# A change to a kernel

A Trainium2 kernel in raw Bass. Each change is traced through the code before it is run; then its result is given, and at the end why.

## The inputs

From the reference program:

~~~python
kernel_name = 'mk_xattn_seq_d2_seqx_r4_763e9c'
~~~

The reference program's inputs, by name, type and shape:

~~~text
x: float32 [4, 1024, 256]
ctx_1024: float32 [4, 154, 256]
L0_xattn_Wq: float32 [256, 256]
L0_xattn_Wk: float32 [256, 256]
L0_xattn_Wv: float32 [256, 256]
L1_xattn_W_Q: float32 [256, 1024]
L1_xattn_W_K: float32 [256, 1024]
L1_xattn_W_V: float32 [256, 1024]
L1_xattn_W_O: float32 [1024, 256]
L1_xattn_ln_gamma: float32 [256]
L1_xattn_ln_beta: float32 [256]
~~~

## The kernel

This version passes the check below. Parts that the changes do not touch are left out, as marked.

~~~python
import concourse.bass as bass
from concourse import mybir
from contextlib import ExitStack
F32 = mybir.dt.float32
F32R = mybir.dt.float32r
ALU = mybir.AluOpType
ACT = mybir.ActivationFunctionType
AX = mybir.AxisListType
P = 128
B, S, J, D = 4, 1024, 154, 256
H, DK = 16, 64
KD = D // P
JT = J - P
TR = 32
JP = P + TR
JW = 192
CH = 512
NT = CH // P
NC = B * S // CH
G = 4
HG = H // G
NS = G * NT
PAIR = 2 * DK
EPS = 1e-5
MASKED = -1.0e9
ZEROED, BLANKED = 6, 5
BANKS = 3
PLACES = ("first", "mid", "last")
KV_STEPS = ((2, 5, 9, 13), (2, 6, 10, 14))
CTX_STEP, X_STEP = 0, 1
PROJECT_STEPS = (7, 8)
NORM_STEPS = (4, 5)
def step_jobs(c, s):
    own, prev, nxt = 0 <= c < NC, 1 <= c <= NC, -1 <= c < NC - 1
    second = c % 2 == 1
    b = c // 2
    at = {place: [] for place in PLACES}
    if nxt and second and s == 0:
        at["mid"].append(("values0", b + 1))
        at["last"].append(("mix0", b + 1))
    if nxt:
        for kind, start in (("turn_y", 4), ("attend0", 3), ("turn_p0", 2), ("scores0", 1)):
            t, between = divmod(s - start, 2)
            if 0 <= t < NT and not between:
                at["mid"].append((kind, c + 1, t))
    if s % 2 == 0:
        g, pair = divmod(s // 2 - 2, 2)
        if g >= 0 and own:
            at["first"].append(("attend", c, g, pair))
        if g < 0 and prev:
            at["first"].append(("attend", c - 1, G + g, pair))
    else:
        g, pair = divmod((s + 5) // 2, 2)
        if g < G and own:
            at["first"].append(("queries", c, g, pair))
        if g >= G and nxt:
            at["first"].append(("queries", c + 1, g - G, pair))
    for half in range(2):
        g, r = divmod(s - PROJECT_STEPS[half], NT)
        if r == 0 and g >= 0 and own:
            at["last"].append(("project", c, g, half))
        if r == 0 and g < 0 and prev:
            at["last"].append(("project", c - 1, g + G, half))
    if s in KV_STEPS[second]:
        g = KV_STEPS[second].index(s)
        if second and nxt:
            at["last"].append(("keys", b + 1, g))
        if not second and own:
            at["last"].append(("values", b, g))
    return at
SETUP_JOBS = [("fold0",)]
BY_DVE_ALONE = ("attend0", "project")
def number_jobs():
    order = list(SETUP_JOBS)
    for c in range(-1, NC + 1):
        for s in range(NS):
            at = step_jobs(c, s)
            order += [job for place in PLACES for job in at[place]]
    return ({job: k for k, job in enumerate(order)},
            {job: k for k, job in enumerate(j for j in order if j[0] not in BY_DVE_ALONE)})
JOB, ACT_JOB = number_jobs()
def bank_of(job):
    return JOB[job] % BANKS
class Period:
    def __init__(self, c0, i=None):
        self.c, self.i = c0, i
    def at(self, count):
        base = count(self.c)
        if self.i is None:
            return base
        rise = count(self.c + 2) - base
        assert count(self.c + 4) == base + 2 * rise
        return base + self.i * rise if rise else base
    def moved(self, job, c):
        by = c - self.c
        if not by:
            return job
        if job[0] in ("keys", "values", "values0", "mix0"):
            by //= 2
        return (job[0], job[1] + by) + job[2:]
    def done(self, job):
        return self.at(lambda c: JOB[self.moved(job, c)] + 1)
    def done_act(self, job):
        return self.at(lambda c: ACT_JOB[self.moved(job, c)] + 1)
    @property
    def own(self):
        return 0 <= self.c < NC
    @property
    def next(self):
        return -1 <= self.c < NC - 1
    def scored(self, s):
        if s + 2 < NS:
            return (self.c, s + 2) if self.own else None
        return (self.c + 1, s + 2 - NS) if self.next else None
    def summed(self, s):
        if s + 1 < NS:
            return (self.c, s + 1) if self.own else None
        return (self.c + 1, s + 1 - NS) if self.next else None
    def splits_weights(self, s):
        second = self.c % 2 == 1
        if s + 1 in KV_STEPS[second] and (self.next if second else self.own):
            return KV_STEPS[second].index(s + 1)
        return None
    def splits_ctx(self, s):
        return s == CTX_STEP and self.c % 2 == 1 and self.next
    def splits_x(self, s):
        return s == X_STEP and self.next
def kv_job_before(c, w):
    b = c // 2
    if c % 2 == 1:
        return ("keys", b + 1, w - 1) if w else ("values", b, G - 1)
    return ("values", b, w - 1) if w else ("keys", b, G - 1)
def run_periods(engine, period):
    period(Period(-1))
    period(Period(0))
    with engine.Fori(0, (NC - 2) // 2) as i:
        period(Period(1, i))
        period(Period(2, i))
    period(Period(NC - 1))
    period(Period(NC))
def cross_attention(nc, xT, x, ctxT, wq0T, wk0T, wv0, wq, wk, wv, wo, gamma, beta, out):
    es = ExitStack()
    with es:
        def sb(name, shape, dt=F32):
            return es.enter_context(nc.sbuf_tensor(name, shape, dt))
        def sem(name):
            return es.enter_context(nc.semaphore(name))
        def split(name, shape):
            return sb(name + "_hi", shape, F32R), sb(name + "_lo", shape, F32R)
        xT_raw = sb("xT_raw", [P, KD, CH])
        x_rows = sb("x_rows", [P, NT, D])
        ctx_raw = sb("ctx_raw", [P, KD, JW])
        wkv_raw = sb("wkv_raw", [P, 2, KD, D])
        gamma_b = sb("gamma_b", [P, D])
        beta_b = sb("beta_b", [P, D])
        xs = split("xs", [P, KD, CH])
        ctx = split("ctx", [P, KD, JW])
        ctx_tail = split("ctx_tail", [P, KD, HG, TR])
        wkv = split("wkv", [P, KD, D])
# ... lines 160 to 202 left out
        def raw_tail(k):
            return ctx_raw[:, k, P:JP].unsqueeze(1).broadcast_to([P, HG, TR])
        score_bank = [es.enter_context(nc.psum_tensor(f"scores{n}", [P, 512], F32)) for n in range(BANKS)]
        job_bank = [es.enter_context(nc.psum_tensor(f"job{n}", [P, 512], F32)) for n in range(BANKS)]
        turned_main = es.enter_context(nc.psum_tensor("turned_main", [P, 512], F32))
        turned_tail = es.enter_context(nc.psum_tensor("turned_tail", [P, 512], F32))
        small_in = sem("small_in")
        ctx_in = sem("ctx_in")
        xT_in = sem("xT_in")
        x_rows_in = sem("x_rows_in")
        wkv_in = [sem("wkv_in0"), sem("wkv_in1")]
# ... lines 214 to 222 left out
        ctx_hi = sem("ctx_hi")
        ctx_lo = sem("ctx_lo")
        x_hi = sem("x_hi")
        x_lo = sem("x_lo")
        wkv_hi = sem("wkv_hi")
        wkv_lo = sem("wkv_lo")
        filled = sem("filled")
        act_part = sem("act_part")
        emptied = sem("emptied")
# ... lines 232 to 259 left out
        def _(sp):
            def ahead(value):
                return value if isinstance(value, int) else sp.snap(value)
            def period(per):
                c, second = per.c, per.c % 2 == 1
                w = wk_v if second else wv_v
                loads_kv = per.next if second else per.own
                place = {}
                if per.next:
                    place["x"] = ahead(per.at(lambda c: c + 2) % NC)
                if second and per.next:
                    place["ctx"] = ahead(per.at(lambda c: (c + 1) // 2 + 1) % B)
                if c >= 1:
                    place["out"] = [ahead(per.at(lambda c: 2 * (c - 1) + half)) for half in range(2)]
                for s in range(NS):
                    if s == 0 and loads_kv:
                        for g in range(2):
                            if c >= 0:
                                sp.wait_ge(wkv_lo, per.at(lambda c: G * (c + 1) - 2 + g + 1))
                            sp.dma_start(wkv_raw[:, g, :, :], w[g]).then_inc(wkv_in[g], 16)
                    if s == CTX_STEP + 1 and second and per.next:
                        sp.wait_ge(ctx_lo, per.at(lambda c: (c + 1) // 2 + 1))
                        sp.dma_start(ctx_raw[:, :, 0:J], ctx_v[place["ctx"]]).then_inc(ctx_in, 16)
                    if s == X_STEP + 1 and per.next:
                        sp.wait_ge(x_lo, per.at(lambda c: c + 2))
                        sp.dma_start(xT_raw[:, :, :], xT_v[place["x"]]).then_inc(xT_in, 16)
                    if s == 11 and per.next:
                        sp.wait_ge(emptied, per.done(("attend0", c + 1, NT - 1)))
                        sp.dma_start(x_rows[:, :, :], x_v[place["x"]]).then_inc(x_rows_in, 16)
                    g = per.splits_weights(s)
                    if g is not None and g < 2:
                        sp.wait_ge(wkv_lo, per.at(lambda c: G * (c + 1) + g + 1))
                        sp.dma_start(wkv_raw[:, g, :, :], w[g + 2]).then_inc(wkv_in[g], 16)
                    for half in range(2):
                        if c >= 1 and s == NORM_STEPS[half] + 2:
                            sp.wait_ge(shifted, per.at(lambda c: 2 * (c - 1) + half + 1))
                            sp.dma_start(out_v[place["out"][half]],
                                         normed[:, half, :, :]).then_inc(normed_free[half], 16)
                    if c == -1 and s == 1:
                        sp.dma_start(wq_raw, wq.rearrange("(k p) n -> p k n", p=P)).then_inc(wq_in, 16)
                        sp.dma_start(wo_raw, wo.rearrange("(k p) n -> p k n", p=P)).then_inc(wo_in, 16)
                if c == -1:
                    sp.dma_start(gamma_b[:, :], gamma.partition_broadcast(P)).then_inc(affine_in, 16)
                    sp.dma_start(beta_b[:, :], beta.partition_broadcast(P)).then_inc(affine_in, 16)
            for dst, src in ((wk0_raw, wk0T), (wq0_raw, wq0T), (wv0_raw, wv0)):
                sp.dma_start(dst, src.rearrange("(k p) n -> p k n", p=P)).then_inc(small_in, 16)
            sp.wait_ge(zeroed, 1)
            sp.dma_start(ctx_raw[:, :, 0:J], ctx_v[0]).then_inc(ctx_in, 16)
            sp.dma_start(xT_raw[:, :, :], xT_v[0]).then_inc(xT_in, 16)
            sp.dma_start(x_rows[:, :, :], x_v[0]).then_inc(x_rows_in, 16)
            run_periods(sp, period)
            for half in range(2):
                sp.wait_ge(normed_free[half], 16 * NC + 1)
            sp.wait_ge(xT_in, 16 * (NC + 1))
            sp.wait_ge(x_rows_in, 16 * (NC + 1))
            sp.wait_ge(ctx_in, 16 * (B + 1))
        @block.gpsimd
        def _(pool):
            for half in range(2):
                pool.memset(normed[:, half, :, :], 0.0).then_inc(normed_free[half], 1)
            pool.memset(probs[:, :, :], 0.0).then_inc(blanked, 1)
            for blank in (*v_tail, *keys):
                pool.memset(blank[:, :, :].bitcast(F32), 0.0).then_inc(blanked, 1)
            pool.wait_ge(zeroed, 3)
            pool.affine_select(out=ident[:, :], in_=ident[:, :], compare_op=ALU.not_equal, fill=1.0,
                               base=0, pattern=[[-1, P]], channel_multiplier=1).then_inc(shaped, 1)
            for t in range(2):
                pool.affine_select(out=mask[:, t, :], in_=mask[:, t, :], compare_op=ALU.is_ge,
                                   fill=MASKED, base=t * P, pattern=[[-1, J]],
                                   channel_multiplier=1).then_inc(shaped, 1)
            def affine(per, half):
                k = per.at(lambda c: 2 * (c - 1) + half + 1)
                pool.wait_ge(centred, k)
                pool.tensor_tensor(normed[:, half, :, :], normed[:, half, :, :],
                                   gamma_b[:, :].unsqueeze(1).broadcast_to([P, 2, D]), ALU.mult)\
                    .then_inc(scaled, 1)
                pool.wait_ge(scaled, k)
                pool.tensor_tensor(normed[:, half, :, :], normed[:, half, :, :],
                                   beta_b[:, :].unsqueeze(1).broadcast_to([P, 2, D]), ALU.add)\
                    .then_inc(shifted, 1)
            def period(per):
                for s in range(NS):
                    at = per.summed(s)
                    if at:
                        c1, s1 = at
                        by = c1 - per.c
                        t = s1 % NT
                        pool.wait_ge(inv_ready, per.at(lambda c: NS * (c + by) + s1 + 1))
                        if c1 > 0 or s1 >= 2:
                            pool.wait_ge(turned, per.at(lambda c: NS * (c + by) + s1 - 1))
                        o = HG * P
                        for dst, first, keys_in in ((probs[:, s1 % 2, 0:o], 0, P), (probs[:, s1 % 2, o:], P, JT)):
                            dst = dst.rearrange("p (h j) -> p h j", h=HG)[:, :, 0:keys_in]
                            last = pool.tensor_tensor(
                                dst, exps[:, s1 % 2, :, first:first + keys_in],
                                inv_sums[:, t, :].unsqueeze(2).broadcast_to([P, HG, keys_in]), ALU.mult)
                        last.then_inc(probs_ready, 1)
                    for half in range(2):
                        if per.c >= 1 and s == NORM_STEPS[half]:
                            pool.wait_ge(var_ready, per.at(lambda c: 2 * (c - 1) + half + 1))
                            pool.tensor_tensor(rstd[:, half, :], var_eps[:, half, :], minus_half[:, :],
                                               ALU.pow).then_inc(rstd_ready, 1)
                        if per.c >= 1 and s == NORM_STEPS[half] + 1:
                            if per.c == 1 and half == 0:
                                pool.wait_ge(affine_in, 32)
                            affine(per, half)
            run_periods(pool, period)
        @block.scalar
        def _(act):
            def copy(dst, src, scale=1.0):
                return act.activation(dst, src, ACT.Copy, scale=scale)
            def job(per, job, bank):
                kind = job[0]
                if kind in BY_DVE_ALONE:
                    return
                if kind != "scores0":
                    act.wait_ge(filled, per.done(job))
                if kind == "fold0":
                    last = copy(fold[0][:, :, :], bank[:, :].rearrange("p (k n) -> p k n", k=KD), 1.0 / 16)
                elif kind == "mix0":
                    last = copy(mix[0][:, :, :], bank[:, 0:2 * JW].rearrange("p (k n) -> p k n", k=KD))
                elif kind == "values0":
                    copy(v0[0][:, :], bank[:, 0:D])
                    last = copy(v0_tail[0:TR, :], bank[0:TR, D:2 * D])
                elif kind == "scores0":
                    t = job[2]
                    act.wait_ge(max0_ready, per.at(lambda c: NT * (c + 1) + t + 1))
                    last = act.activation(exps0[:, t % 2, :], bank[:, 0:J], ACT.Exp,
                                          bias=neg_max0[:, t % 2:t % 2 + 1],
                                          accum_out=sums0[:, t % 2:t % 2 + 1])
                elif kind == "turn_p0":
                    last = copy(pt0[0][:, :], bank[:, 0:2 * P])
                elif kind == "turn_y":
                    t, par = job[2], job[1] % 2
                    last = copy(yT[0][:, par, :, t * P:(t + 1) * P],
                                bank[:, 0:2 * P].rearrange("p (k n) -> p k n", k=KD))
                elif kind == "queries":
                    last = copy(qT[0][:, job[2] % 2, job[3], :], bank[:, :])
                elif kind == "attend":
                    last = copy(cT[0][:, job[2] % 2, job[3], :], bank[:, :])
                elif kind == "values":
                    g = job[2]
                    copy(v_main[:, g * D:(g + 1) * D], bank[:, 0:D])
                    for q in range(HG):
                        o = (q % 2) * DK
                        last = copy(v_tail[0][q * TR:(q + 1) * TR, g, o:o + DK],
                                    bank[q * TR:(q + 1) * TR, D + q * DK:D + (q + 1) * DK])
                elif kind == "keys":
                    g = job[2]
                    src = bank[:, 0:2 * JW].rearrange("p (k n) -> p k n", k=2)
                    for a in range(2):
                        r = slice(a * DK, (a + 1) * DK)
                        last = copy(keys[0][r, 2 * g:2 * g + 2, a * J:(a + 1) * J], src[r, :, 0:J], 1.0 / 8)
                last.then_inc(act_part, 1)
            def jobs(per, s, place):
                for j in step_jobs(per.c, s)[place]:
                    job(per, j, job_bank[bank_of(j)])
            def period(per):
                for s in range(NS):
                    c, g, t = per.c, s // NT, s % NT
                    if c == -1 and s == 2:
                        act.wait_ge(blanked, BLANKED)
                    if c == -1 and s in (4, 12):
                        w, raw = (wq_s, wq_raw) if s == 4 else (wo_s, wo_raw)
                        act.wait_ge(wq_in if s == 4 else wo_in, 16)
                        copy(w[0][:, :, :].rearrange("p k n -> p (k n)"), raw).then_inc(setup_hi, 1)
                    w = per.splits_weights(s)
                    if w is not None:
                        if kv_job_before(c, w) in JOB:
                            act.wait_ge(filled, per.done(kv_job_before(c, w)))
                        act.wait_ge(wkv_in[w % 2], per.at(lambda c: 16 * (2 * (c + 1) + w // 2 + 1)))
                        copy(wkv[0][:, :, :], wkv_raw[:, w % 2, :, :]).then_inc(wkv_hi, 1)
                    if per.splits_ctx(s):
                        act.wait_ge(ctx_in, per.at(lambda c: 16 * ((c + 1) // 2 + 1)))
                        copy(ctx[0][:, :, :], ctx_raw[:, :, :])
                        for k in range(KD):
                            last = copy(ctx_tail[0][:, k, :, :], raw_tail(k))
                        last.then_inc(ctx_hi, 1)
                    if per.splits_x(s):
                        act.wait_ge(xT_in, per.at(lambda c: 16 * (c + 2)))
                        copy(xs[0][:, :, :], xT_raw[:, :, :]).then_inc(x_hi, 1)
                    jobs(per, s, "first")
                    if per.own:
                        act.wait_ge(turned, per.at(lambda c: NS * c + s + 1))
                        if c == 0 and s == 0:
                            act.wait_ge(setup_lo, 5)
                        if t == 0:
                            over = ("attend", c, g - 2, 1) if g >= 2 else ("attend", c - 1, g + 2, 1)
                            if over in JOB:
                                act.wait_ge(filled, per.done(over))
                        copy(pt_main[:, g % 2, :, t * P:(t + 1) * P],
                             turned_main[:, :].rearrange("p (h n) -> p h n", h=HG)).then_inc(main_out, 1)
                        if t == NT - 1:
                            over = ("attend", c, g - 1, 1) if g >= 1 else ("attend", c - 1, G - 1, 1)
                            if over in JOB:
                                act.wait_ge(filled, per.done(over))
                            copy(pt_tail[0][:, :], turned_tail[:, :]).then_inc(tail_hi, 1)
                    jobs(per, s, "mid")
                    if per.scored(s):
                        c1, s1 = per.scored(s)
                        by = c1 - c
                        t1 = s1 % NT
                        for pair in range(2):
                            u = 2 * s1 + pair
                            if pair == 0 and (c1 > 0 or s1 >= 2):
                                act.wait_ge(probs_ready, per.at(lambda c: NS * (c + by) + s1 - 1))
                            act.wait_ge(max_ready, per.at(lambda c: 2 * NS * (c + by) + u + 1))
                            for a in range(2):
                                h = 2 * pair + a
                                last = act.activation(
                                    exps[:, s1 % 2, h, :], score_bank[u % BANKS][:, a * J:(a + 1) * J],
                                    ACT.Exp, bias=neg_max[:, t1, h:h + 1], accum_out=sums[:, t1, h:h + 1])
                            last.then_inc(exp_ready, 1)
                    jobs(per, s, "last")
            act.wait_ge(small_in, 48)
            for dst, src in ((wk0_s[0], wk0_raw), (wq0_s[0], wq0_raw), (wv0_s[0][:, :, :], wv0_raw)):
                copy(dst, src).then_inc(setup_hi, 1)
            for j in SETUP_JOBS:
                job(Period(-1), j, job_bank[bank_of(j)])
            run_periods(act, period)
        @block.vector
        def _(dve):
            def lo(dst, whole, hi):
                return dve.tensor_tensor(dst, whole, hi.bitcast(F32), ALU.subtract)
            def lo_scaled(dst, whole, scale, hi):
                return dve.scalar_tensor_tensor(dst, whole, scale, hi.bitcast(F32), ALU.mult, ALU.subtract)
            def finish_scores0(per, s):
                for j in step_jobs(per.c, s)["mid"]:
                    if j[0] == "scores0":
                        t = j[2] % 2
# ... lines 490 to 492 left out
                        dve.tensor_scalar(probs0[:, t, 0:P], exps0[:, t, 0:P], inv_sums0[:, t:t + 1],
                                          None, ALU.mult)
                        dve.tensor_scalar(
                            probs0[:, t, P:].rearrange("p (r j) -> p r j", j=TR)[:, :, 0:JT],
                            exps0[:, t, P:J].unsqueeze(1).broadcast_to([P, P // TR, JT]),
                            inv_sums0[:, t:t + 1], None, ALU.mult).then_inc(emptied, 1)
            def job(per, job, bank):
                kind = job[0]
                if kind in BY_DVE_ALONE or kind == "scores0":
                    dve.wait_ge(filled, per.done(job))
                else:
                    dve.wait_ge(act_part, per.done_act(job))
# ... lines 505 to 558 left out
            def tile_stats(per, half):
                dve.wait_ge(emptied, per.done(("project", per.c - 1, G - 1, half)))
                for t in range(2):
                    last = dve.bn_stats(stats[:, half, t, :], acc[:, 2 * half + t, :])
                last.then_inc(stats_ready, 1)
            def moments(per, half):
                for t in range(2):
                    last = dve.bn_aggr(mean_var[:, half, t, :], stats[:, half, t, :])
                last.then_inc(moments_ready, 1)
                dve.wait_ge(moments_ready, per.at(lambda c: 2 * (c - 1) + half + 1))
                dve.tensor_scalar(var_eps[:, half, :], mean_var[:, half, :, 1], EPS, None, ALU.add)\
                   .then_inc(var_ready, 1)
            def centre(per, half):
                dve.wait_ge(rstd_ready, per.at(lambda c: 2 * (c - 1) + half + 1))
                dve.wait_ge(normed_free[half], per.at(lambda c: 16 * (c - 1) + 1))
                for t in range(2):
                    last = dve.tensor_scalar(normed[:, half, t, :], acc[:, 2 * half + t, :],
                                             mean_var[:, half, t, 0:1], rstd[:, half, t:t + 1],
                                             ALU.subtract, ALU.mult)
                last.then_inc(centred, 1)
            def jobs(per, s, place):
                for j in step_jobs(per.c, s)[place]:
                    job(per, j, job_bank[bank_of(j)])
            def period(per):
                for s in range(NS):
                    c, g, t = per.c, s // NT, s % NT
                    if per.summed(s):
                        c1, s1 = per.summed(s)
                        by, t1 = c1 - c, s1 % NT
                        dve.wait_ge(exp_ready, per.at(lambda c: 2 * (NS * (c + by) + s1 + 1)))
                        dve.reciprocal(inv_sums[:, t1, :], sums[:, t1, :]).then_inc(inv_ready, 1)
                    if c == -1 and s == 2:
                        dve.wait_ge(blanked, BLANKED)
                    if c == -1 and s in (4, 12):
                        w, raw = (wq_s, wq_raw) if s == 4 else (wo_s, wo_raw)
                        dve.wait_ge(setup_hi, 4 if s == 4 else 5)
                        lo(w[1][:, :, :].rearrange("p k n -> p (k n)"), raw,
                           w[0][:, :, :].rearrange("p k n -> p (k n)")).then_inc(setup_lo, 1)
                    w = per.splits_weights(s)
                    if w is not None:
                        dve.wait_ge(wkv_hi, per.at(lambda c: G * (c + 1) + w + 1))
                        lo(wkv[1][:, :, :], wkv_raw[:, w % 2, :, :], wkv[0][:, :, :]).then_inc(wkv_lo, 1)
                    if per.splits_ctx(s):
                        dve.wait_ge(ctx_hi, per.at(lambda c: (c + 1) // 2 + 1))
                        lo(ctx[1][:, :, :], ctx_raw[:, :, :], ctx[0][:, :, :])
                        for k in range(KD):
                            last = lo(ctx_tail[1][:, k, :, :], raw_tail(k), ctx_tail[0][:, k, :, :])
                        last.then_inc(ctx_lo, 1)
                    if per.splits_x(s):
                        dve.wait_ge(x_hi, per.at(lambda c: c + 2))
                        lo(xs[1][:, :, :], xT_raw[:, :, :], xs[0][:, :, :]).then_inc(x_lo, 1)
                    for half in range(2):
                        if c >= 1 and s == NORM_STEPS[half]:
                            tile_stats(per, half)
                            dve.wait_ge(stats_ready, per.at(lambda c: 2 * (c - 1) + half + 1))
                    jobs(per, s, "first")
                    for half in range(2):
                        if c >= 1 and s == NORM_STEPS[half]:
                            moments(per, half)
                        if c >= 1 and s == NORM_STEPS[half] + 1:
                            centre(per, half)
                    if per.own and t == NT - 1:
                        dve.wait_ge(tail_hi, per.at(lambda c: G * c + g + 1))
                        lo(pt_tail[1][:, :], turned_tail[:, :], pt_tail[0][:, :]).then_inc(tail_lo, 1)
                    jobs(per, s, "mid")
                    if per.scored(s):
                        c1, s1 = per.scored(s)
                        by, t1 = c1 - c, s1 % NT
                        for pair in range(2):
                            u = 2 * s1 + pair
                            two = score_bank[u % BANKS][:, 0:2 * J].rearrange("p (h j) -> p h j", h=2)
                            dve.wait_ge(scores_ready, per.at(lambda c: 2 * NS * (c + by) + u + 1))
                            if c1 % 2 == 0 and t1 < 2:
                                if c1 == 0 and s1 == 0 and pair == 0:
                                    dve.wait_ge(shaped, 3)
                                dve.tensor_tensor(two, two, mask[:, t1, :].unsqueeze(1).broadcast_to([P, 2, J]),
                                                  ALU.add).then_inc(masked, 1)
                                dve.wait_ge(masked, per.at(
                                    lambda c: 4 * G * ((c + by) // 2) + 4 * (s1 // NT) + 2 * t1 + pair + 1))
                            dve.tensor_reduce(neg_max[:, t1, 2 * pair:2 * pair + 2], two, AX.X, ALU.max,
                                              negate=True).then_inc(max_ready, 1)
                    finish_scores0(per, s)
                    jobs(per, s, "last")
            dve.memset(ctx_raw[:, :, :], 0.0).then_inc(zeroed, 1)
            dve.memset(ident[:, :], 0.0).then_inc(zeroed, 1)
            dve.memset(mask[:, :, :], 0.0).then_inc(zeroed, 1)
            dve.memset(v0_tail[:, :].bitcast(F32), 0.0).then_inc(zeroed, 1)
            dve.memset(probs0[:, :, :], 0.0).then_inc(zeroed, 1)
            dve.memset(minus_half[:, :], -0.5).then_inc(zeroed, 1)
            for n, (dst, src, hi) in enumerate(((wk0_s[1], wk0_raw, wk0_s[0]), (wq0_s[1], wq0_raw, wq0_s[0]),
                                                (wv0_s[1][:, :, :], wv0_raw, wv0_s[0][:, :, :]))):
                dve.wait_ge(setup_hi, n + 1)
                lo(dst, src, hi).then_inc(setup_lo, 1)
            for j in SETUP_JOBS:
                job(Period(-1), j, job_bank[bank_of(j)])
            run_periods(dve, period)
        @block.tensor
        def _(pe):
            def product(dst, left, right, start=True, stop=True):
                n = len(left)
                for k in range(n):
                    (lh, ll), (rh, rl) = left[k], right[k]
                    for m, (a, b) in enumerate(((lh, rh), (lh, rl), (ll, rh))):
                        last = nc.tensor.matmul(dst, a, b, start=start and k == 0 and m == 0,
                                                stop=stop and k == n - 1 and m == 2,
                                                skip_group_check=not (start and stop))
                return last
            def tiles(pair, cols, *lead):
                return [tuple(part[(slice(None), *lead, k, cols)] for part in pair) for k in range(KD)]
            def job(per, job, bank):
                kind = job[0]
                if JOB[job] >= BANKS:
                    pe.wait_ge(emptied, per.at(lambda c: JOB[per.moved(job, c)] - BANKS + 1))
                if kind == "fold0":
                    pe.wait_ge(setup_lo, 2)
                    for k in range(KD):
                        last = product(bank[:, k * D:(k + 1) * D],
                                       [tuple(w[:, kk, k * P:(k + 1) * P] for w in wk0_s) for kk in range(KD)],
                                       [tuple(w[:, kk, :] for w in wq0_s) for kk in range(KD)])
                elif kind == "values0":
                    if per.c == -1:
                        pe.wait_ge(setup_lo, 3)
                    pe.wait_ge(ctx_lo, per.at(lambda c: (c + 1) // 2 + 1))
                    product(bank[:, 0:D], tiles(ctx, slice(0, P)), tiles(wv0_s, slice(0, D)))
                    last = product(bank[:, D:2 * D], [tuple(part[:, k, :, :].rearrange("p h j -> p (h j)") for part in ctx_tail) for k in range(KD)], tiles(wv0_s, slice(0, D)))
                elif kind == "mix0":
                    if per.c == -1:
                        pe.wait_ge(emptied, JOB[("fold0",)] + 1)
                    for k in range(KD):
                        last = product(bank[:, k * JW:(k + 1) * JW], tiles(fold, slice(k * P, (k + 1) * P)),
                                       tiles(ctx, slice(0, JW)))
                elif kind == "scores0":
                    t = job[2]
                    if t == 0:
                        pe.wait_ge(x_lo, per.at(lambda c: c + 2))
                        if job[1] % 2 == 0:
                            pe.wait_ge(emptied, per.done(("mix0", job[1] // 2)))
                    last = product(bank[:, 0:JW], tiles(xs, slice(t * P, (t + 1) * P)), tiles(mix, slice(0, JW)))
                elif kind == "turn_p0":
                    t = job[2]
                    pe.wait_ge(emptied, per.done(("scores0", job[1], t)))
                    if per.c == -1 and t == 0:
                        pe.wait_ge(shaped, 1)
                    nc.tensor.transpose(bank[:, 0:P], probs0[:, t % 2, 0:P], ident[:, :])
                    last = nc.tensor.transpose(bank[:, P:2 * P], probs0[:, t % 2, P:2 * P], ident[:, :])
                elif kind == "attend0":
                    pe.wait_ge(emptied, per.done(("turn_p0", job[1], job[2])))
                    dst = bank[:, 0:D]
                    product(dst, [(pt0[0][:, 0:P], pt0[1][:, 0:P])], [(v0[0][:, :], v0[1][:, :])], stop=False)
                    for part in range(2):
                        last = nc.tensor.matmul(dst, pt0[part][:, P:2 * P], v0_tail[:, :], start=False,
                                                stop=part == 1, skip_group_check=True)
                elif kind == "turn_y":
                    t, par = job[2], job[1] % 2
                    pe.wait_ge(emptied, per.done(("attend0", job[1], t)))
                    for k in range(KD):
                        last = nc.tensor.transpose(bank[:, k * P:(k + 1) * P],
                                                   y_rows[:, par, t, k * P:(k + 1) * P], ident[:, :])
                elif kind == "queries":
                    g, pair, par = job[2], job[3], job[1] % 2
                    if g == 0 and pair == 0:
                        if per.c == -1:
                            pe.wait_ge(setup_lo, 4)
                        pe.wait_ge(emptied, per.done(("turn_y", job[1], NT - 1)))
                    col = (2 * g + pair) * PAIR
                    last = product(bank[:, :], tiles(wq_s, slice(col, col + PAIR)),
                                   tiles(yT, slice(0, CH), par))
                elif kind in ("keys", "values"):
                    b, g = job[1], job[2]
                    pe.wait_ge(wkv_lo, per.at(lambda c: G * (c + 1) + g + 1))
                    if kind == "keys":
                        for pair in range(2):
                            last = product(bank[:, pair * JW:(pair + 1) * JW],
                                           tiles(wkv, slice(pair * PAIR, (pair + 1) * PAIR)),
                                           tiles(ctx, slice(0, JW)))
                    else:
                        product(bank[:, 0:D], tiles(ctx, slice(0, P)), tiles(wkv, slice(0, D)))
                        last = product(bank[:, D:2 * D], [tuple(part[:, k, :, :].rearrange("p h j -> p (h j)") for part in ctx_tail) for k in range(KD)], tiles(wkv, slice(0, D)))
                elif kind == "attend":
                    c, g, pair = job[1], job[2], job[3]
                    by = c - per.c
                    if pair == 0:
                        pe.wait_ge(main_out, per.at(lambda c: NS * (c + by) + NT * (g + 1)))
                        pe.wait_ge(tail_lo, per.at(lambda c: G * (c + by) + g + 1))
                        if c % 2 == 0:
                            pe.wait_ge(emptied, per.done(("values", c // 2, g)))
                    r = slice(pair * DK, (pair + 1) * DK)
                    product(bank[:, :], [(v_tail[0][r, g, :], v_tail[1][r, g, :])],
# ... lines 747 to 753 left out
                elif kind == "project":
                    c, g, half = job[1], job[2], job[3]
                    by = c - per.c
                    pe.wait_ge(emptied, per.done(("attend", c, g, 1)))
                    if c == 0 and g == 0 and half == 0:
                        pe.wait_ge(setup_lo, 5)
                    for t in range(2):
                        col = (2 * half + t) * P
                        last = product(bank[:, t * D:(t + 1) * D],
                                       [tuple(x[:, g % 2, pair, col:col + P] for x in cT) for pair in range(2)],
                                       [tuple(w[:, 2 * g + pair, :] for w in wo_s) for pair in range(2)])
                last.then_inc(filled, 1)
            def jobs(per, s, place):
                for j in step_jobs(per.c, s)[place]:
                    job(per, j, job_bank[bank_of(j)])
            def turn(per, s):
                g, t = s // NT, s % NT
                pe.wait_ge(probs_ready, per.at(lambda c: NS * c + s + 1))
                if per.c > 0 or s > 0:
                    pe.wait_ge(main_out, per.at(lambda c: NS * c + s))
                for h in range(HG):
                    nc.tensor.transpose(turned_main[:, h * P:(h + 1) * P], probs[:, s % 2, h * P:(h + 1) * P], ident[:, :])
                if t == 0 and (per.c > 0 or g > 0):
                    pe.wait_ge(tail_lo, per.at(lambda c: G * c + g))
                nc.tensor.transpose(turned_tail[:, t * P:(t + 1) * P], probs[:, s % 2, HG * P:], ident[:, :])\
                  .then_inc(turned, 1)
            def scores(per, s):
                c1, s1 = per.scored(s)
                by, g, t = c1 - per.c, s1 // NT, s1 % NT
                if t == 0:
                    pe.wait_ge(emptied, per.done(("queries", c1, g, 1)))
                    if c1 % 2 == 0:
                        pe.wait_ge(emptied, per.done(("keys", c1 // 2, g)))
                for pair in range(2):
                    u = 2 * s1 + pair
                    reuse = 2 if u < 2 else BANKS
                    if c1 > 0 or u >= BANKS:
                        pe.wait_ge(exp_ready, per.at(lambda c: 2 * NS * (c + by) + u - reuse + 1))
                    product(score_bank[u % BANKS][:, 0:2 * J],
                            [tuple(q[:, g % 2, pair, t * P:(t + 1) * P] for q in qT)],
                            [tuple(k[:, 2 * g + pair, :] for k in keys)]).then_inc(scores_ready, 1)
            def period(per):
                for s in range(NS):
                    jobs(per, s, "first")
                    if per.own:
                        turn(per, s)
                    jobs(per, s, "mid")
                    if per.scored(s):
                        scores(per, s)
                    jobs(per, s, "last")
            pe.wait_ge(zeroed, ZEROED)
            for j in SETUP_JOBS:
                job(Period(-1), j, job_bank[bank_of(j)])
            run_periods(pe, period)
_NAMES = ("xT", "x", "ctxT", "wq0T", "wk0T", "wv0", "wq", "wk", "wv", "wo", "gamma", "beta")
def kernel(**inputs):
# ... lines 810 to 822 left out
    for name in _NAMES:
        a = np.ascontiguousarray(layouts[name])
        arrays[name + "_dram"] = a
        args.append(nc.dram_tensor(name + "_dram", a.shape, mybir.dt.from_np(a.dtype), kind="ExternalInput").ap())
    args.append(nc.dram_tensor("out_dram", (B * S, D), F32, kind="ExternalOutput").ap())
# ... lines 828 to 831 left out
~~~

## The check

Each version is built for the chip and then run in the instruction-level simulator with its race detector on. The run must end, and the outputs must be finite and agree with the reference within bounds. A version can fail by a data race, a semaphore race, a deadlock, NaN or inf, wrong values, a read of memory that it has not written, or a refusal by the build. The simulator fills memory that was never written with NaN and refuses most reads of bytes that still belong to an earlier tile.

## Change 1, to the kernel above

~~~diff
--- before.py
+++ after.py
@@ -27,17 +27,18 @@
 BANKS = 3
 PLACES = ("first", "mid", "last")
 KV_STEPS = ((2, 5, 9, 13), (2, 6, 10, 14))
-CTX_STEP, X_STEP = 0, 1
+CTX_STEP, X_STEP = 0, 0
 PROJECT_STEPS = (7, 8)
-NORM_STEPS = (4, 5)
+NORM_STEPS = (4, 6)
 def step_jobs(c, s):
     own, prev, nxt = 0 <= c < NC, 1 <= c <= NC, -1 <= c < NC - 1
     second = c % 2 == 1
     b = c // 2
     at = {place: [] for place in PLACES}
     if nxt and second and s == 0:
-        at["mid"].append(("values0", b + 1))
         at["last"].append(("mix0", b + 1))
+    if nxt and second and s == 1:
+        at["last"].append(("values0", b + 1))
     if nxt:
         for kind, start in (("turn_y", 4), ("attend0", 3), ("turn_p0", 2), ("scores0", 1)):
             t, between = divmod(s - start, 2)
@@ -46,9 +47,9 @@
     if s % 2 == 0:
         g, pair = divmod(s // 2 - 2, 2)
         if g >= 0 and own:
-            at["first"].append(("attend", c, g, pair))
+            at["mid"].append(("attend", c, g, pair))
         if g < 0 and prev:
-            at["first"].append(("attend", c - 1, G + g, pair))
+            at["mid"].append(("attend", c - 1, G + g, pair))
     else:
         g, pair = divmod((s + 5) // 2, 2)
         if g < G and own:
@@ -327,6 +328,8 @@
                 pool.affine_select(out=mask[:, t, :], in_=mask[:, t, :], compare_op=ALU.is_ge,
                                    fill=MASKED, base=t * P, pattern=[[-1, J]],
                                    channel_multiplier=1).then_inc(shaped, 1)
+            def lo(dst, whole, hi):
+                return pool.tensor_tensor(dst, whole, hi.bitcast(F32), ALU.subtract)
             def affine(per, half):
                 k = per.at(lambda c: 2 * (c - 1) + half + 1)
                 pool.wait_ge(centred, k)
@@ -354,6 +357,19 @@
                                 dst, exps[:, s1 % 2, :, first:first + keys_in],
                                 inv_sums[:, t, :].unsqueeze(2).broadcast_to([P, HG, keys_in]), ALU.mult)
                         last.then_inc(probs_ready, 1)
+                    if per.splits_x(s):
+                        pool.wait_ge(xT_in, per.at(lambda c: 16 * (c + 2)))
+                        pool.tensor_copy(xs[0][:, :, :], xT_raw[:, :, :]).then_inc(x_hi, 1)
+                        pool.wait_ge(x_hi, per.at(lambda c: c + 2))
+                        lo(xs[1][:, :, :], xT_raw[:, :, :], xs[0][:, :, :]).then_inc(x_lo, 1)
+                    w = per.splits_weights(s)
+                    if w is not None:
+                        if kv_job_before(per.c, w) in JOB:
+                            pool.wait_ge(filled, per.done(kv_job_before(per.c, w)))
+                        pool.wait_ge(wkv_in[w % 2], per.at(lambda c: 16 * (2 * (c + 1) + w // 2 + 1)))
+                        pool.tensor_copy(wkv[0][:, :, :], wkv_raw[:, w % 2, :, :]).then_inc(wkv_hi, 1)
+                        pool.wait_ge(wkv_hi, per.at(lambda c: G * (c + 1) + w + 1))
+                        lo(wkv[1][:, :, :], wkv_raw[:, w % 2, :, :], wkv[0][:, :, :]).then_inc(wkv_lo, 1)
                     for half in range(2):
                         if per.c >= 1 and s == NORM_STEPS[half]:
                             pool.wait_ge(var_ready, per.at(lambda c: 2 * (c - 1) + half + 1))
@@ -423,21 +439,12 @@
                         w, raw = (wq_s, wq_raw) if s == 4 else (wo_s, wo_raw)
                         act.wait_ge(wq_in if s == 4 else wo_in, 16)
                         copy(w[0][:, :, :].rearrange("p k n -> p (k n)"), raw).then_inc(setup_hi, 1)
-                    w = per.splits_weights(s)
-                    if w is not None:
-                        if kv_job_before(c, w) in JOB:
-                            act.wait_ge(filled, per.done(kv_job_before(c, w)))
-                        act.wait_ge(wkv_in[w % 2], per.at(lambda c: 16 * (2 * (c + 1) + w // 2 + 1)))
-                        copy(wkv[0][:, :, :], wkv_raw[:, w % 2, :, :]).then_inc(wkv_hi, 1)
                     if per.splits_ctx(s):
                         act.wait_ge(ctx_in, per.at(lambda c: 16 * ((c + 1) // 2 + 1)))
                         copy(ctx[0][:, :, :], ctx_raw[:, :, :])
                         for k in range(KD):
                             last = copy(ctx_tail[0][:, k, :, :], raw_tail(k))
                         last.then_inc(ctx_hi, 1)
-                    if per.splits_x(s):
-                        act.wait_ge(xT_in, per.at(lambda c: 16 * (c + 2)))
-                        copy(xs[0][:, :, :], xT_raw[:, :, :]).then_inc(x_hi, 1)
                     jobs(per, s, "first")
                     if per.own:
                         act.wait_ge(turned, per.at(lambda c: NS * c + s + 1))
@@ -594,19 +601,12 @@
                         dve.wait_ge(setup_hi, 4 if s == 4 else 5)
                         lo(w[1][:, :, :].rearrange("p k n -> p (k n)"), raw,
                            w[0][:, :, :].rearrange("p k n -> p (k n)")).then_inc(setup_lo, 1)
-                    w = per.splits_weights(s)
-                    if w is not None:
-                        dve.wait_ge(wkv_hi, per.at(lambda c: G * (c + 1) + w + 1))
-                        lo(wkv[1][:, :, :], wkv_raw[:, w % 2, :, :], wkv[0][:, :, :]).then_inc(wkv_lo, 1)
                     if per.splits_ctx(s):
                         dve.wait_ge(ctx_hi, per.at(lambda c: (c + 1) // 2 + 1))
                         lo(ctx[1][:, :, :], ctx_raw[:, :, :], ctx[0][:, :, :])
                         for k in range(KD):
                             last = lo(ctx_tail[1][:, k, :, :], raw_tail(k), ctx_tail[0][:, k, :, :])
                         last.then_inc(ctx_lo, 1)
-                    if per.splits_x(s):
-                        dve.wait_ge(x_hi, per.at(lambda c: c + 2))
-                        lo(xs[1][:, :, :], xT_raw[:, :, :], xs[0][:, :, :]).then_inc(x_lo, 1)
                     for half in range(2):
                         if c >= 1 and s == NORM_STEPS[half]:
                             tile_stats(per, half)
~~~

### Trace

1. Hunks in order.
- Constants: `X_STEP` 1 to 0 (xs, xT_raw, x_hi, x_lo, SP's xT load). `NORM_STEPS` (4,5) to (4,6) (stats, mean_var, rstd, normed, SP's output steps).
- `step_jobs`: `values0` moves from s=0 "mid" to s=1 "last". `mix0` stays at s=0 "last". Job numbers and job banks change; ctx, ctx_tail, mix and v0 are read or written.
- `attend` moves from "first" to "mid" (cT, pt_main, pt_tail, job banks, filled, emptied).
- Pool gains `lo`, the x split and the weight split (xs, wkv, x_hi, x_lo, wkv_hi, wkv_lo).
- ACT loses its hi copies of wkv and xs, with the waits on filled, wkv_in and xT_in.
- DVE loses both lo parts, with the waits on wkv_hi and x_hi.

2. X split at s=0. Question: can Pool overwrite `xs` while PE still runs `scores0` of the previous period? `scores0` runs at s = 1, 3, 5, 7 of period c-1. Before the split, Pool in period c-1, s=15 has waited `inv_ready` for (c,0), and that stands on DVE's reciprocal, ACT's exp, and PE's `scores(c,0)` issued at s=14. Matmuls complete in program order by the Trainium skill's TensorE page, so the `scores0` at s=7 finished before. For c=-1 there is no earlier reader. The reads of xT_raw: the copy increments x_hi, Pool waits x_hi ≥ c+2, then lo increments x_lo, and SP reloads at s=1 behind `sp.wait_ge(x_lo, ...c + 2)`. At c=-1 the values are xT_in 16, x_hi 1, x_lo 1. They agree.

3. Norm steps. `project(c-1,3,half)` falls at s=3 and s=4, "last". tile_stats now runs at s=4 and s=6, and centre at s=5 and s=7. The next writer of acc half 1 is `project(c,0,1)` at s=8; of half 0, `project(c,0,0)` at s=7 "last", after centre(0) at s=5. Pool computes rstd at 4 and 6 and the affine at 5 and 7; SP stores at 6 and 8. The counts 2(c-1)+half+1 still rise in order half 0, half 1. No cycle: DVE's centre(1) at s=7 needs Pool's rstd of s=6, which needs DVE's var_ready of s=6.

4. Order of `values0` and `mix0`. For c=-1: before the change the jobs ran fold0 (0), values0 (1), mix0 (2). Now they run fold0 (0), mix0 (1), scores0(0,0) (2), values0 (3). Both jobs read `ctx`. The question is who guards ctx for the first reader. The wait stands in values0 only: `pe.wait_ge(ctx_lo, per.at(lambda c: (c + 1) // 2 + 1))`. The mix0 branch has `if per.c == -1: pe.wait_ge(emptied, JOB[("fold0",)] + 1)` and then `product(..., tiles(fold, ...), tiles(ctx, slice(0, JW)))`. It has no wait on ctx_hi or ctx_lo.

5. Is mix0 ordered behind the ctx split by anything else? PE in period -1, s=0: "first" is empty (`queries` begins at g ≥ G, and (0+5) is not used at even s); `per.own` is false, so no turn; "mid" holds no job (scores0 starts at s=1, and attend needs prev); `per.scored(0)` is None because own is false. Then "last" runs mix0. `JOB[job] >= BANKS` is 1 ≥ 3, false. The only wait is emptied ≥ 1.
DVE raises emptied to 1 in `for j in SETUP_JOBS: job(...)`, before `run_periods(dve, period)`. Only then does it reach `dve.wait_ge(ctx_hi, 1)` and `lo(ctx[1][:, :, :], ctx_raw[:, :, :], ctx[0][:, :, :])`. So ctx[1] is written strictly after the increment that releases mix0, with nothing between the lo and the matmuls. ACT's `copy(ctx[0][:, :, :], ctx_raw[:, :, :])` also follows its fold0 part, and act_part was incremented before it. Neither half of ctx is ordered against PE's reads. The architecture page of the Trainium skill says the engines run independently unless a semaphore joins them.

6. Middle trip, c=1. PE at s=0: turn(16), attend(0,3,0), scores(1,2), then mix0(1). Its bank wait is on an older job's emptied count. The probs_ready, exp_ready and tail_lo waits met there come from steps at or before s=0. DVE's ctx split of s=0 comes after its reciprocal at the head of that step. The attend job's emptied is counted after the split, but mix0's bank wait reaches only three jobs back. Attend(0,3,0), two jobs at most in front, is not covered by it. The same race returns with ctx of batch 1 replacing batch 0. The last odd trip with next, c=5, is alike.

7. values0 at s=1 "last" keeps its own ctx_lo wait, and its results feed attend0 at s=3, which waits on emptied of turn_p0 (s=2), a later job number. `finish_scores0` (partly left out) increments emptied before jobs "last", so scores0 (2) precedes values0 (3) in DVE order as in JOB. That part holds.

8. attend in "mid". attend(c,g,0) runs at s=4g+4 and attend(c,g,1) at 4g+6, now after turn. The pt_tail overwrite at 4g+3 waits on attend(c,g-1,1), issued at 4g+2; the pt_main overwrite at s=4g waits on attend(c,g-2,1), issued at 4g-2. Both are earlier on PE. scores0 occurs only at odd s, so emptied increments keep JOB order. project(c,g,0) at 4g+7 waits for attend(c,g,1). No cycle appears.

9. Weight split on Pool. For w=0 at s=1 Pool waits filled of the last reader of wkv, wkv_in[0], then copies, waits wkv_hi ≥ G(c+1)+1 and subtracts. PE's reader at s=2 waits wkv_lo ≥ G(c+1)+1. SP's reloads wait wkv_lo. At each step Pool's probs_ready comes before the split, so PE's turn on those probs is not held behind it. All operands are in SBUF, so the ban on Pool touching PSUM is not met. Whether Pool writes float32r outputs with the same rounding, the Trainium skill does not say; nothing printed shows a refusal.

10. Weighing. The X split, norm steps, attend move and weight split trace clean. The lost order is mix0 against ctx: certain on every schedule at c=-1, in the first jobs of the kernel. Its symptom could also be a read of never-written `ctx[1]`, but the primary fault is two unordered accesses to the same SBUF bytes on different engines, which the race detector watches. The forecast is a data race on ctx between PE's mix0 reads and the ACT and DVE writes, with an unwritten read as the runner-up.

Verdict before the run: it fails with a data race (chance of passing: 3 in 100).

### Result

The version failed with a data race.

~~~text
RaceCondition: Single-core race (core 0)
READ(ctx_hi) without proper synchronization with prior op WRITE(ctx_hi) which is Activation instruction #5, but this READ is only synchronized with Activation instructions through #4.
Prior Instruction I-790 : ACT Activation wait:S[ctx_in]>=16 out=[dt.float32r@ctx_hi_set:[[384, 128], [1, 384]]] in=[dt.float32@ctx_raw_set:[[384, 128], [1, 384]], 0, 1, 0] func=ActivationFunctionType.Copy 
Current Instruction I-3595 :  PE Matmult wait:S[emptied]>=1 out=[dt.float32@job1_set:[[512, 128], [1, 192]]] in=[dt.float32r@ctx_hi_set:[[384, 128], [1, 192]], dt.float32r@fold_hi_set:[[512, 128], [1, 128]]] start_tensor_calc=True stop_tensor_calc=False tile_size=(128, 128) tile_position=(0, 0) 
~~~

## Trying a fix

Steps 4 and 5 found it. I-3595 is `mix0`'s first matmul into job1, waiting only for `emptied` >= 1, while I-790, Activation instruction #5, writes `ctx_hi`. `mix0` now precedes `values0`, so it needs the `ctx_lo` wait itself; this also covers the odd periods of step 6.

~~~diff
--- before.py
+++ after.py
@@ -685,4 +685,5 @@
                     if per.c == -1:
                         pe.wait_ge(emptied, JOB[("fold0",)] + 1)
+                    pe.wait_ge(ctx_lo, per.at(lambda c: (c + 1) // 2 + 1))
                     for k in range(KD):
                         last = product(bank[:, k * JW:(k + 1) * JW], tiles(fold, slice(k * P, (k + 1) * P)),
~~~

`ctx_lo` rises after DVE has waited for `ctx_hi`, so the wait covers both halves; the counts are 1 at period -1 and 2 at period 1. ACT and DVE split ctx at the head of step 0, which needs nothing from PE's "last" jobs there, so no cycle forms. The remaining risk is a hidden fault in the splits moved to Pool, such as its float32r copies, or in left-out lines. A pass is likely. Chance of passing: 86 in 100.

The patched version passed the check.

The run confirms that the race is gone and that no cycle forms, in the simulator only, since the patched version was not run on a chip. The patch cures the fault and gives up no part of the change. PE holds `mix0` only until the split it reads is done. The wait left in `values0` becomes redundant. Issuing `values0` ahead of `mix0` at s = 0, "last", would also restore the order, but takes back part of the change.

## Why change 1 failed

The rule that decides the case comes from the code and the message: a reader on a different engine from its producer needs a wait, its own or an earlier one in its engine's stream, that covers that producer. Before the change `values0` went first, and its `ctx_lo` wait held PE's stream ahead of `mix0` as well. The Trainium skill's overview page says engines synchronise only through semaphores, so a chip could multiply stale or unwritten ctx (not run).

The trace in hindsight. Steps 4 and 5 decided it, and they hold: job numbers 0 to 3 recount correctly, and emptied ≥ 1 is the only wait that `mix0` itself makes at c = -1. The failing run showed the ctx_hi read. The ctx_lo half and the repeat at c = 1 and c = 5 in step 6 follow from the code and were not shown by that message. The patched version's pass agrees with the clean findings of steps 2, 3, 7, 8 and 9. On the float32r writes by Pool that step 9 left open, it shows that the build accepts them and that the outputs stay within bounds in the simulator; it shows nothing about the chip. Step 7 leans on the partly omitted `finish_scores0`, though its printed increment suffices.

To carry over. When a change reorders two jobs on one engine that read the same buffer, check which job carries the wait for that buffer's writer and whether every reader still has a covering wait, its own or an earlier one in that engine's stream.
